# A change to a kernel

A Trainium2 kernel in raw Bass. Each change is traced through the code before it is run; then its result is given, and at the end why.

## The inputs

From the reference program:

~~~python
kernel_name = 'mk_xattn_ffn_d1_seqx_r8_f7d8eb'
~~~

The reference program's inputs, by name, type and shape:

~~~text
x: float32 [32, 56, 128]
ctx_1024: float32 [32, 1500, 128]
mask_BxSxS2_bf1: bool [32, 56, 1500]
L0_xattn_Wk: float32 [128, 128]
L0_xattn_bk: float32 [128]
L0_xattn_Wq: float32 [128, 128]
L0_xattn_bq: float32 [128]
L0_xattn_Wv: float32 [128, 128]
L0_xattn_bv: float32 [128]
L0_xattn_Wo: float32 [128, 128]
L0_xattn_bo: float32 [128]
L0_ffn_gate_w: float32 [128, 8]
L0_ffn_gate_b: float32 [8]
L0_ffn_w1: float32 [8, 128, 512]
L0_ffn_b1: float32 [8, 512]
L0_ffn_w2: float32 [8, 512, 128]
L0_ffn_b2: float32 [8, 128]
~~~

## The kernel

This version passes the check below. Parts that the changes do not touch are left out, as marked.

~~~python
from contextlib import ExitStack
import numpy as np
import concourse.bass as bass
from concourse import mybir
B, S, S2, D = 32, 56, 1500, 128
H, HD = 16, 8
E, FF, TOP_K = 8, 512, 2
CAP = int(1.25 * B * S / E)
SLOT_TILES, SLOT_TILE = 3, 96
SLOTS = SLOT_TILE * SLOT_TILES
PAD = 64
PAIRS = B // 2
GP = 2
GROUPS = PAIRS // GP
GT = GP * 2 * PAD
# ... lines 16 to 22 stand in the diff
REC = D + E + 2
RECS = 3
N_DST = TOP_K * PAIRS * 128
FAR = 8192.0
GONE = -1.0e30
CHUNKS = [(n, 4) for n in range(0, PAIRS, 4)]
KQ = 4
KCH = 25
N_KCH = S2 // KQ // KCH
# ... lines 32 to 38 stand in the diff
SCALE = float(1.0 / np.sqrt(np.float32(HD)))
# ... lines 40 to 46 stand in the diff
def post_order():
    uses = [("kept", 0), ("mean", 0)]
    for g in range(1, GROUPS + 3):
        for kind, t in (("mix", 2 * (g - 2) + 1), ("gate", g - 3), ("wo", g - 2), ("rank", g - 3), ("mix", 2 * (g - 1))):
            if 0 <= t < (PAIRS if kind == "mix" else GROUPS):
                uses.append((kind, t))
    return {use: i for i, use in enumerate(uses)}
RING, POST = act_order(), post_order()
def wait(eng, sem, value):
    if value <= 0:
        return
    eng.wait_ge(sem, value)
def hold(eng, passed):
    eng.sem_inc(passed, 1)
def build(nc, x, ctx_t, ctx, mask, wqk, wvo, consts_b, w1, b1, w2, b2, out):
    f32, bf16, i32, u8 = mybir.dt.float32, mybir.dt.bfloat16, mybir.dt.int32, mybir.dt.uint8
    ALU, ACT, X = mybir.AluOpType, mybir.ActivationFunctionType, mybir.AxisListType.X
    add, sub, mult = ALU.add, ALU.subtract, ALU.mult
    with ExitStack() as stack:
        def sb(name, shape, dt=f32):
            return stack.enter_context(nc.sbuf_tensor(name, shape, dt))
        def sem(name):
            return stack.enter_context(nc.semaphore(name))
        def dram(name, shape, dt=f32):
            return nc.dram_tensor(name, shape, dt, kind="Internal").ap()
        slots_d = dram("slots_d", (E * SLOTS, REC))
        choice_d = dram("choice_d", (N_DST, D))
        sums_d = dram("sums_d", (KQ * B, D))
        ident = sb("ident", [128, 128])
        warm = sb("warm", [128, 512], bf16)
        cb = sb("cb", [128, CB], bf16)
        ident_b, before, valid = cb[:, 0:128], cb[:, CB_BEFORE:CB_BEFORE + 128], cb[:, CB_VALID:CB_VALID + 128]
# ... lines 79 to 87 stand in the diff
        bo_s = wvo_s[:, WVO_BO:WVO]
        b1_s = sb("b1_s", [128, E, FC])
        b2_s = sb("b2_s", [128, E, D])
        xs = sb("xs", [128, PAIRS, D])
        x2 = sb("x2", [128, PAIRS, D])
        ctxT = sb("ctxT", [128, B, 2, PAD])
        m8 = sb("m8", [128, PAIRS, S], u8)
        mc = sb("mc", [128, PAIRS, S], bf16)
        some = sb("some", [128, PAIRS], bf16)
        bias = sb("bias", [128, PAIRS, PAD], bf16)
# ... lines 98 to 101 left out
        quarter = sb("quarter", [B, KQ, D])
        mean = sb("mean", [B, D])
        stat1, mv1 = sb("stat1", [128, GP, 6]), [sb(f"mv1_{i}", [128, GP, 2]) for i in range(2)]
        ve1, rs1, nb1 = (sb(n, [128, GP]) for n in ("ve1", "rs1", "nb1"))
# ... lines 106 to 113 stand in the diff
        probsT = [sb(f"probsT{p}", [128, HP, 128]) for p in range(GP)]
        rden = sb("rden", [128, GP, H])
        y = sb("y", [128, GP, D])
        yT = sb("yT", [128, GT])
# ... lines 118 to 120 left out
        xn2T = sb("xn2T", [128, GT])
# ... lines 122 to 127 left out
        earlier = sb("earlier", [128, E], bf16)
# ... lines 129 to 132 left out
        w1_s = sb("w1_s", [128, E, FF])
        w2_s = sb("w2_s", [128, E, FC, D])
# ... lines 135 to 141 left out
        zeros = sb("zeros", [128, E * SLOTS // 128, REC])
        chosen = sb("chosen", [128, TOP_K, PAIRS, D])
        score_p = stack.enter_context(nc.psum_tensor("score_p", [128, 2, 512], f32))
        bank = [score_p[:, i, :] for i in range(2)]
        bank += [stack.enter_context(nc.psum_tensor(f"bank{i}", [128, 512], f32)) for i in range(2, 8)]
        score_b, probT_b, ring_b, post_b = bank[0:2], bank[2:4], bank[4:6], bank[6:8]
        x_in = [sem(f"x_in{i}") for i in range(3)]
        ctx_in = [sem(f"ctx_in{i}") for i in range(3)]
        wqk_in, mask_in, wvo_in, wb_in, consts_in = (sem(n) for n in ("wqk_in", "mask_in", "wvo_in", "wb_in", "consts_in"))
        mean_done, meanT_ev, slow_dma, slow_step = (sem(n) for n in ("mean_done", "meanT_ev", "slow_dma", "slow_step"))
        slots_cleared, choices_cleared, zeros_done, empties_done = (
            sem(n) for n in ("slots_cleared", "choices_cleared", "zeros_done", "empties_done"))
        passed = {n: sem(f"passed_{n}") for n in ("dve", "pool", "act")}
        const_step, warm_done, one_done, bias_step, bias_done, bias_late, bias_gone, probs_clear, vals_clear = (
# ... lines 156 to 169 stand in the diff
            sem(n) for n in ("top_d", "onehot_d", "gap_d", "ratio_d", "weigh_step", "weigh_d", "taken_d", "earlier_d", "place",
                             "slot_d", "token_d", "lower_d"))
        disp_out = [sem(f"disp_out{i}") for i in range(RECS)]
        w1_in, w2_in = sem("w1_in"), sem("w2_in")
        xg_in = [sem(f"xg_in{e}") for e in range(E)]
        xgT_d, xgT_ev, up_d, hid_a, hid_v = (sem(n) for n in ("xgT_d", "xgT_ev", "up_d", "hid_a", "hid_v"))
        down_d, b2w_d, upper_d, dst_d, ow_d = (sem(n) for n in ("down_d", "b2w_d", "upper_d", "dst_d", "ow_d"))
        comb_out = [sem(f"comb_out{i}") for i in range(2)]
        lower_in = sem("lower_in")
        upper_in = [sem(f"upper_in{c}") for c in range(len(CHUNKS))]
        lower_add, out_d, out_out = (sem(n) for n in ("lower_add", "out_d", "out_out"))
        block = stack.enter_context(nc.Block())
        slots_v = slots_d.rearrange("(e t p) r -> e p t r", t=SLOT_TILES, p=SLOT_TILE)
        choice_v = choice_d.rearrange("(k p n) d -> p k n d", k=TOP_K, p=128)
        w1v = w1.rearrange("e d f -> d e f")
        w2v = w2.rearrange("e (f p) d -> p e f d", p=128)
        def ring(kind, t):
            return ring_b[RING[kind, t] % 2]
        def filled(kind, t):
            return RING[kind, t] + 1
        def post(kind, t):
            return post_b[POST[kind, t] % 2]
        def posted(kind, t):
# ... lines 193 to 200 stand in the diff
            return bank[6 + e % 2][0:SLOT_TILE, D * t:D * (t + 1)]
        def load_upper(eng, c):
            n, size = CHUNKS[c]
            eng.dma_start(chosen[:, 1, n:n + size], choice_v[:, 1, n:n + size]).then_inc(upper_in[c], 16)
# ... lines 205 to 209 left out
        def _(sp):
            sp.dma_start(xs[:, 0:GP, :], x[:, 0:GP, :]).then_inc(x_in[0], 16)
            sp.dma_start(ctxT[:, 0:2 * GP], ctx_t[:, 0:2 * GP]).then_inc(ctx_in[0], 16)
            sp.dma_start(xs[:, GP:2 * GP, :], x[:, GP:2 * GP, :]).then_inc(x_in[1], 16)
# ... lines 214 to 230 stand in the diff
            for e in range(E):
                sp.dma_start(xg[:, e], slots_v[e]).then_inc(xg_in[e], 16)
            sp.wait_ge(comb_out[0], 16 * SLOT_TILES * 4)
            sp.wait_ge(comb_out[1], 16 * SLOT_TILES * 3)
            sp.dma_start(chosen[:, 0], choice_v[:, 0]).then_inc(lower_in, 16)
            sp.wait_ge(comb_out[1], 16 * SLOT_TILES * 4)
            for c in (0, 2):
                load_upper(sp, c)
            for c in (0, 2):
                store(sp, c)
            sp.wait_ge(out_out, 16 * len(CHUNKS))
            sp.wait_ge(slots_cleared, 16)
            sp.wait_ge(choices_cleared, 16 * TOP_K)
        @block.gpsimd
        def _(pool):
            gp = nc.gpsimd
# ... lines 247 to 285 left out
            def add_tokens(t):
                wait(pool, disp_out[t % RECS], 16 * TOP_K * GP * (t // RECS))
                gp.tensor_copy(rec[t % RECS][:, :, TOKEN], token[:, GP * t:GP * (t + 1)]).then_inc(token_d, 1)
            def power2(t):
                pool.wait_ge(ve2_d, t + 1)
                wait(pool, xn2_d, GP * t)
                gp.tensor_tensor(rs2[:], ve2[:], minus_half[:], ALU.pow).then_inc(rs2_d, 1)
# ... lines 293 to 311 left out
            def scatter(t):
                pool.wait_ge(xn2_d, GP * (t + 1))
                pool.wait_ge(lower_d, t + 1)
                pool.wait_ge(token_d, t + 1)
                pool.wait_ge(weigh_d, t + 1)
                pool.wait_ge(slot_d, t + 1)
                hold(pool, passed["pool"])
                if t == 0:
                    pool.wait_ge(slots_cleared, 16)
                for p in range(GP):
                    for k in range(TOP_K):
                        gp.indirect_dma_start(
                            out=slots_d, out_offset=bass.IndirectOffsetOnAxis(ap=slot_i[t % 2][:, k, p:p + 1], axis=0),
                            in_=rec[t % RECS][:, p, :], in_offset=None, bounds_check=E * SLOTS - 1,
                            oob_is_err=False).then_inc(disp_out[t % RECS], 16)
# ... lines 327 to 333 stand in the diff
            means()
            power1(2)
            gp.memset(zeros[:], 0.0).then_inc(zeros_done, 1)
            pool.wait_ge(zeros_done, 1)
            gp.memset(zeros[:, :, TOKEN], FAR).then_inc(empties_done, 1)
            pool.wait_ge(wvo_in, 16)
# ... lines 340 to 354 stand in the diff
                    for t in range(3 * g, min(3 * g + 3, GROUPS)):
                        add_bo(t)
            def send(e, i):
                if e == 0:
                    pool.wait_ge(choices_cleared, 16 * TOP_K)
# ... lines 360 to 370 left out
        def _(act):
            sc = nc.scalar
# ... lines 373 to 377 left out
            sc.activation(rows_kept[:], one_row[0:1, 0:1], ACT.Exp).then_inc(table_in, 1)
            def normalise(t):
                act.wait_ge(nb1_d, t + 1)
                if t:
                    act.wait_ge(ring_d, filled("norm", t - 1))
                for p in range(GP):
                    sc.activation(xn[:, p, :], xs[:, GP * t + p, :], ACT.Identity, bias=nb1[:, p:p + 1],
                                  scale=rs1[:, p:p + 1]).then_inc(xn_d, 1)
            def empty_queries(kind, t):
                act.wait_ge(ring_d, filled(kind, t))
                wait(act, score_d, GP * (t - 1))
# ... lines 389 to 403 stand in the diff
            def empty_norm(t):
                act.wait_ge(ring_d, filled("norm", t))
                if t:
                    act.wait_ge(ring_d, filled("qk" if t > 1 else "q", t - 1))
                sc.activation(xnT[:], ring("norm", t)[:, 0:GT], ACT.Copy).then_inc(ring_ev, 1)
            def empty_v(t):
                if t == 0:
                    act.wait_ge(vals_clear, 3)
                act.wait_ge(ring_d, filled("v", t))
                if t >= 2:
                    act.wait_ge(post_d, posted("mix", GP * (t - 1) - 1))
                for j in range(2):
                    half = slice(PAD * j, PAD * (j + 1))
                    last = sc.activation(vals[t % 2][half, :, :, (HD + 1) * j:(HD + 1) * j + HD],
# ... lines 418 to 420 left out
            def empty_y(t):
                act.wait_ge(ring_d, filled("y", t))
                if t:
                    act.wait_ge(post_d, posted("wo", t - 1))
                sc.activation(yT[:], ring("y", t)[:, 0:GT], ACT.Identity, bias=bv_s).then_inc(ring_ev, 1)
            def empty_moe(t):
                act.wait_ge(ring_d, filled("moe", t))
                if t:
                    act.wait_ge(post_d, posted("gate", t - 1))
                sc.activation(xn2T[:], ring("moe", t)[:, 0:GT], ACT.Copy).then_inc(ring_ev, 1)
            def exponential(n):
                if not 0 <= n < PAIRS:
                    return
                act.wait_ge(sub_d, n + 1)
                heads = probs[n % GP][:, :, 0:KEYS]
                sc.activation(heads, heads, ACT.Exp).then_inc(exp_d, 1)
            def evacuate(u):
                if not 0 <= u < UNITS:
                    return
                n, i = u // 2, u % 2
                act.wait_ge(probT_d, u + 1)
                if n >= 2:
                    act.wait_ge(post_d, posted("mix", n - 2))
                sc.activation(probsT[n % GP][:, 4 * i:4 * i + 4, :].rearrange("a h q -> a (h q)"), probT_b[i][:],
                              ACT.Copy).then_inc(probT_ev, 1)
            def ratios(t):
# ... lines 447 to 505 stand in the diff
                sc.activation(xgT[i][:], bank[4 + i][:, 0:SLOTS], ACT.Copy).then_inc(xgT_ev, 1)
                for f in (0, 2):
                    act.wait_ge(up_d, FC * e + f + 1)
                    sc.activation(hid[i][:, f, :], bank[f][:, 0:SLOTS], ACT.Relu, bias=b1_s[:, e, f:f + 1])\
# ... lines 510 to 518 left out
        def _(dve):
# ... lines 520 to 528 left out
            def statistics1(t):
                dve.wait_ge(tile_in(x_in, t), 16)
                hold(dve, passed["dve"])
                stats(GP * t, xs, stat1, mv1[t % 2], stat1_d, mv1_d, GP * t)
                wait(dve, rs1_d, t)
                ve.tensor_scalar(ve1[:], mv1[t % 2][:, :, 1], 1e-5, None, add).then_inc(ve1_d, 1)
            def shift1(t):
                dve.wait_ge(rs1_d, t + 1)
                wait(dve, xn_d, GP * t)
                ve.scalar_tensor_tensor(nb1[:], mv1[t % 2][:, :, 0], -1.0, rs1[:], mult, mult).then_inc(nb1_d, 1)
# ... lines 539 to 544 left out
            def softmax(n):
                if not 0 <= n < PAIRS:
                    return
                p = n % GP
                heads = score_p[:].rearrange("q i (h k) -> q (i h) k", k=PAD)[:, :, 0:KEYS]
                dve.wait_ge(score_d, n + 1)
                ve.reduce_max(row_max[:, p, :], heads, X).then_inc(max_d, 1)
                wait(dve, probT_d, 2 * n - 2)
                dve.wait_ge(max_d, n + 1)
                ve.tensor_tensor(probs[p][:, :, 0:KEYS], heads, row_max[:, p, :].unsqueeze(2).broadcast_to([128, H, KEYS]),
                                 sub).then_inc(sub_d, 1)
            def divide(n):
                t, p = n // GP, n % GP
                dve.wait_ge(post_d, posted("mix", n))
                heads = post("mix", n)[:, 0:HP * VW].rearrange("q (h d) -> q h d", d=HD + 1)
                ve.reciprocal(rden[:, p, :], heads[:, :, HD]).then_inc(rden_d, 1)
                dve.wait_ge(rden_d, n + 1)
                if t:
                    dve.wait_ge(ring_d, filled("y", t - 1))
                ve.tensor_tensor(y[:, p, :].rearrange("q (h d) -> q h d", d=HD), heads[:, :, 0:HD],
                                 rden[:, p, :].unsqueeze(2).broadcast_to([128, H, HD]), mult).then_inc(post_read, 1)
            def residual(t):
                dve.wait_ge(xbo_d, t + 1)
# ... lines 568 to 573 stand in the diff
                wait(dve, rs2_d, t)
                ve.tensor_scalar(ve2[:], mv2[t % 2][:, :, 1], 1e-5, None, add).then_inc(ve2_d, 1)
            def records(t):
                dve.wait_ge(rs2_d, t + 1)
                wait(dve, disp_out[t % RECS], 16 * TOP_K * GP * (t // RECS))
                hold(dve, passed["dve"])
                for p in range(GP):
                    ve.tensor_scalar(rec[t % RECS][:, p, 0:D], x2[:, GP * t + p, :], mv2[t % 2][:, p, 0:1], rs2[:, p:p + 1],
                                     sub, mult).then_inc(xn2_d, 1)
            def choose(t):
                gates = post("gate", t)
                dve.wait_ge(post_d, posted("gate", t))
# ... lines 586 to 590 left out
                for p in range(GP):
                    last = ve.max_index(top_i[:, p, :], top[:, p, :], gates[:, E * p:E * (p + 1)])
# ... lines 593 to 604 left out
            def slots(t):
# ... lines 606 to 615 left out
                if t >= 2:
                    dve.wait_ge(disp_out[(t - 2) % RECS], 16 * TOP_K * GP * ((t - 2) // RECS + 1))
                with nc.allow_low_precision(reason="slots are whole numbers, summed in float32"):
                    ve.reduce_sum(slot_i[t % 2][:], slot_k[:], X).then_inc(slot_d, 1)
            def mean_column(batches, last):
                dve.wait_ge(post_d, posted("mean", 0))
                n = batches.stop - batches.start
                step = ve.tensor_copy(ctxT[:, batches, :, S], post("mean", 0)[:, batches].unsqueeze(2).broadcast_to([128, n, 2]))
                step.then_inc(meanT_ev, 1)
                if last:
                    dve.wait_ge(meanT_ev, 2)
                    dve.sem_inc(post_read, 1)
# ... lines 628 to 634 stand in the diff
            for i in range(2):
                ve.memset(vals[i][0:PAD, :, :, HD], 1.0)
                last = ve.memset(vals[i][PAD:128, :, :, VW - 1], 1.0)
            last.then_inc(vals_clear, 1)
# ... lines 639 to 644 stand in the diff
            keep(slice(0, GP), 0)
# ... lines 646 to 654 stand in the diff
            ve.tensor_scalar(bias[:, GP:, S], some[:, GP:], GONE, None, mult).then_inc(bias_gone, 1)
            shift1(1)
            softmax(0)
            dve.wait_ge(post_d, posted("kept", 0))
            ve.reduce_sum(rows_kept[:], post("kept", 0)[0:1, 0:PAIRS], X).then_inc(post_read, 1)
            dve.wait_ge(post_read, posted("kept", 0))
            ve.tensor_scalar(all_gone[:], rows_kept[:], B * S - 0.5, None, ALU.is_lt).then_inc(flag_done, 1)
            statistics1(2)
            shift1(2)
            dve.wait_ge(ctx_in[0], 16)
            dve.wait_ge(ctx_in[1], 16)
            mean_column(slice(0, 4 * GP), False)
            statistics1(3)
            softmax(1)
            shift1(3)
# ... lines 670 to 694 stand in the diff
                    ve.tensor_scalar(hid[i][:, f, :], bank[f][:, 0:SLOTS], b1_s[:, e, f:f + 1], 0.0, add, ALU.max)\
                        .then_inc(hid_v, 1)
                dve.wait_ge(xg_in[e], 16)
                wait(dve, comb_out[i], 16 * SLOT_TILES * (e // 2))
                ve.tensor_scalar(upper[:], xg[:, e, :, LOWER], e - 0.5, float(PAIRS * 128), ALU.is_lt, mult)\
# ... lines 700 to 702 left out
                wait(dve, ow_d, SLOT_TILES * e)
# ... lines 704 to 724 left out
        def _(pe):
# ... lines 726 to 739 left out
            def norm(t):
# ... lines 741 to 748 left out
            def project(t):
                pe.wait_ge(ring_ev, filled("norm", t))
                to = take_ring("qk", t)
                project_queries(to)
                project_keys(to, t, GT).then_inc(ring_d, 1)
            def values(t):
                if t == 0:
                    pe.wait_ge(wvo_in, 16)
                pe.wait_ge(meanT_ev, 1 if t < 2 else 2)
                to = take_ring("v", t)
                for b in range(2 * GP):
                    last = mm(to[:, D * b:D * (b + 1)], ctxT[:, 2 * GP * t + b].rearrange("c j k -> c (j k)"),
                              wvo_s[:, 0:D], start=True, stop=True)
# ... lines 762 to 799 stand in the diff
                    return
                p, i = u // 2 % GP, u % 2
                if u == 0:
                    pe.wait_ge(probs_clear, GP)
                pe.wait_ge(exp_d, u // 2 + 1)
                wait(pe, probT_ev, u - 1)
                for h in range(4):
                    hp = 4 * i + h
                    last = tr(probT_b[i][:, 128 * h:128 * (h + 1)],
                              probs[p][:, 2 * hp:2 * hp + 2, :].rearrange("q h k -> q (h k)"), ident[:])
                last.then_inc(probT_d, 1)
            def mix(n):
# ... lines 812 to 817 left out
                for hp in range(HP):
                    for j in range(2):
                        last = mm(to[PAD * j:PAD * (j + 1), VW * hp:VW * (hp + 1)],
# ... lines 821 to 823 left out
            def turn_y(t):
                pe.wait_ge(post_read, posted("mix", GP * t + 1))
                transposes(take_ring("y", t), y).then_inc(ring_d, 1)
            def turn_moe(t):
                pe.wait_ge(xn2_d, GP * (t + 1))
                transposes(take_ring("moe", t), rec[t % RECS]).then_inc(ring_d, 1)
            def output(t):
                pe.wait_ge(ring_ev, filled("y", t))
                to = take_post("wo", t)
                for p in range(GP):
                    last = mm(to[:, 128 * p:128 * (p + 1)], yT[:, 128 * p:128 * (p + 1)], wvo_s[:, D:2 * D],
                              start=True, stop=True)
                last.then_inc(post_d, 1)
            def gate(t):
                pe.wait_ge(ring_ev, filled("moe", t))
                to = take_post("gate", t)
                mm(to[:, 0:GP * E], one_row[:], wvo_s[0:1, WVO_GB:WVO_GB + GP * E], start=True, stop=False,
                   skip_group_check=True)
                for p in range(GP):
                    last = mm(to[:, E * p:E * (p + 1)], xn2T[:, 128 * p:128 * (p + 1)],
                              wvo_s[:, WVO_GATE:WVO_GATE + E], start=False, stop=True, skip_group_check=True)
                last.then_inc(post_d, 1)
            def ranks(t):
# ... lines 847 to 852 left out
                mm(to, valid, earlier[:].unsqueeze(1).broadcast_to([128, GP, E]), start=False, stop=True,
                   skip_group_check=True).then_inc(post_d, 1)
            pe.wait_ge(warm_done, 1)
            keep_warm(WARM_START)
            pe.wait_ge(wqk_in, 16)
            project_keys(take_ring("k", 0), 0, 0).then_inc(ring_d, 1)
            pe.wait_ge(ident_done, 1)
# ... lines 860 to 906 stand in the diff
                for t in range(SLOT_TILES):
                    last = tr(bank[4 + i][:, SLOT_TILE * t:SLOT_TILE * (t + 1)], xg[:, e, t, 0:D],
                              ident[0:SLOT_TILE, 0:SLOT_TILE])
                last.then_inc(xgT_d, 1)
            def expert(e, i):
                if e == 0:
                    pe.wait_ge(w1_in, 16)
                pe.wait_ge(xgT_ev, e + 1)
                wait(pe, hid_a, 2 * e)
                wait(pe, hid_v, 2 * e)
# ... lines 917 to 924 left out
                if e < E - 1:
                    for f in range(FC):
                        pe.wait_ge(hid_v if f % 2 else hid_a, 2 * e + 1 + f // 2)
                        for t in range(SLOT_TILES):
                            last = mm(down(e, t), hid[i][:, f, SLOT_TILE * t:SLOT_TILE * (t + 1)], w2_s[:, e, f, :],
# ... lines 930 to 932 left out
                else:
                    for t in range(SLOT_TILES):
                        for f in range(FC):
                            if t == 0:
                                pe.wait_ge(hid_v if f % 2 else hid_a, 2 * e + 1 + f // 2)
                            last = mm(down(e, t), hid[i][:, f, SLOT_TILE * t:SLOT_TILE * (t + 1)], w2_s[:, e, f, :],
# ... lines 939 to 944 left out
def kernel(x, ctx_1024, mask_BxSxS2_bf1, L0_xattn_Wk, L0_xattn_bk, L0_xattn_Wq, L0_xattn_bq, L0_xattn_Wv,
# ... lines 946 to 949 left out
    def by_pair(a):
        a = np.asarray(a)
        padded = np.zeros((B, PAD, a.shape[2]), a.dtype)
        padded[:, 0:S] = a
        return padded.reshape(PAIRS, 2, PAD, a.shape[2]).transpose(1, 2, 0, 3).reshape(2 * PAD, PAIRS, a.shape[2])
    ctx_1024 = np.asarray(ctx_1024)
    ctx_t = np.zeros((D, B, 2, PAD), ctx_1024.dtype)
    ctx_t[:, :, :, 0:S] = ctx_1024[:, 0:S].transpose(2, 0, 1)[:, :, None]
    p, c = np.arange(128)[:, None], np.arange(128)[None, :]
    row_ok = p % PAD < S
# ... lines 960 to 966 stand in the diff
                          np.broadcast_to(np.tile(np.asarray(L0_ffn_gate_b), GP), (128, GP * E)),
                          np.broadcast_to(np.asarray(L0_xattn_bo), (128, D))], 1)
    consts_b = np.concatenate([p == c, (c > p) & row_ok, (c >= 0) & row_ok, np.arange(S)[None, :] <= p % PAD,
                               np.broadcast_to(np.tile(base, GP), (128, GP * E)), np.ones((128, 128))], 1)\
        .astype(mybir.dt.np(mybir.dt.bfloat16))
# ... lines 972 to 987 left out
    rows = run_bass_kernel_spmd(nc, [feed], core_ids=[0]).results[0]["out"]
    return np.ascontiguousarray(rows.reshape(2, PAD, PAIRS, D).transpose(2, 0, 1, 3).reshape(B, PAD, D)[:, 0:S])
~~~

## The check

Each version is built for the chip and then run in the instruction-level simulator with its race detector on. The run must end, and the outputs must be finite and agree with the reference within bounds. A version can fail by a data race, a semaphore race, a deadlock, NaN or inf, wrong values, a read of memory that it has not written, or a refusal by the build. The simulator fills memory that was never written with NaN and refuses most reads of bytes that still belong to an earlier tile. The race detector takes semaphore waits and drains, with what follows from them, as order. Queue order serves between TensorE's matmuls and transposes, except in the row-tile case below; on another engine it does not order a compute instruction's write after an earlier compute instruction's read, whatever the distance. It also counts as data races, when nothing orders them, two engines on one PSUM bank and 32-partition quadrant, reads included; two matmuls from different row tiles of one tiling mode into one bank and quadrant; and two Pool instructions in which different Q7 cores both read or both write the same 16 partitions, the cores being counted from each operand's start partition. A wait on an engine's compute instruction covers its earlier compute instructions. Most reads of SBUF or PSUM bytes last written under another tensor's name are refused, padding included.

## Change 1, to the kernel above

~~~diff
--- before.py
+++ after.py
@@ -16,7 +16,8 @@
 UNITS = 2 * PAIRS
 KEYS = S + 1
 HP = H // 2
-HALF = H // 2
+SLAB, SLABS = 32, 4
+SH = SLAB // HD
 VW = 2 * (HD + 1)
 FC = FF // 128
 WEIGHT, TOKEN, LOWER = D, D + E, D + E + 1
@@ -32,7 +33,7 @@
 WARM_START, WARM_SLOTS = 11, 20
 CB_BEFORE, CB_VALID, CB_CAUSAL, CB_BASE, CB_ONE = 128, 256, 384, 384 + S, 384 + S + GP * E
 CB = CB_ONE + 128
-WQK_LAST, WQK_HEAD, WQK_EXPERT, WQK_TOKEN = 2 * D + 3, 2 * D + 3 + E, 2 * D + 3 + E + HALF, 2 * D + 3 + 2 * E + HALF
+WQK_LAST, WQK_HEAD, WQK_EXPERT, WQK_TOKEN = 2 * D + 3, 2 * D + 3 + E, 2 * D + 3 + E + SH, 2 * D + 3 + 2 * E + SH
 WQK = WQK_TOKEN + PAIRS
 WVO_GATE, WVO_GB, WVO_BO = 2 * D, 2 * D + E, 2 * D + E + GP * E
 WVO = WVO_BO + D
@@ -40,7 +41,7 @@
 def act_order():
     uses = [("k", 0), ("norm", 0), ("q", 0), ("norm", 1), ("qk", 1), ("v", 0), ("norm", 2), ("qk", 2)]
     for g in range(1, GROUPS + 3):
-        for kind, t in (("moe", g - 3), ("norm", g + 2), ("y", g - 2), ("v", g), ("qk", g + 2)):
+        for kind, t in (("norm", g + 2), ("moe", g - 3), ("v", g), ("y", g - 2), ("qk", g + 2)):
             if 0 <= t < GROUPS:
                 uses.append((kind, t))
     return {use: i for i, use in enumerate(uses)}
@@ -79,9 +80,10 @@
         causal, base_row, one_row_b = cb[:, CB_CAUSAL:CB_CAUSAL + S], cb[0:1, CB_BASE:CB_BASE + GP * E], cb[0:1, CB_ONE:CB]
         wqk_s = sb("wqk_s", [128, WQK])
         bk_s, bv_s = wqk_s[:, 2 * D + 1:2 * D + 2], wqk_s[:, 2 * D + 2:2 * D + 3]
-        last_slot, head_of = wqk_s[:, WQK_LAST:WQK_LAST + E], wqk_s[:, WQK_HEAD:WQK_HEAD + HALF]
+        last_slot, head_of = wqk_s[:, WQK_LAST:WQK_LAST + E], wqk_s[:, WQK_HEAD:WQK_HEAD + SH]
         expert_no, token = wqk_s[:, WQK_EXPERT:WQK_EXPERT + E], wqk_s[:, WQK_TOKEN:WQK]
         bqs = sb("bqs", [128, 1])
+        bk_head = sb("bk_head", [128, SH])
         minus_half, minus_one = sb("minus_half", [128, GP]), sb("minus_one", [128, GP])
         one_row = sb("one_row", [1, 128])
         wvo_s = sb("wvo_s", [128, WVO])
@@ -106,8 +108,7 @@
         xn = sb("xn", [128, GP, D])
         xnT = sb("xnT", [128, GT])
         queries = [sb(f"queries{i}", [128, GT]) for i in range(2)]
-        keys = [sb(f"keys{i}", [128, GT]) for i in range(2)]
-        head_keys = [sb(f"head_keys{i}", [128, HALF, GT]) for i in range(2)]
+        head_keys = [sb(f"head_keys{i}", [128, SH, GT]) for i in range(2)]
         vals = [sb(f"vals{i}", [128, 2 * GP, HP, VW]) for i in range(2)]
         row_max = sb("row_max", [128, GP, H])
         probs = [sb(f"probs{p}", [128, H, PAD]) for p in range(GP)]
@@ -156,14 +157,12 @@
             sem(n) for n in ("const_step", "warm_done", "one_done", "bias_step", "bias_done", "bias_late", "bias_gone",
                              "probs_clear", "vals_clear"))
         table_in = sem("table_in")
-        ident_done, keys_clear, heads_clear = sem("ident_done"), sem("keys_clear"), sem("heads_clear")
+        ident_done, heads_clear, bk_head_done = sem("ident_done"), sem("heads_clear"), sem("bk_head_done")
         flag_step, flag_done, bqs_done = (sem(n) for n in ("flag_step", "flag_done", "bqs_done"))
         stat1_d, mv1_d, ve1_d, rs1_d, nb1_d, xn_d, xbo_d = (
             sem(n) for n in ("stat1_d", "mv1_d", "ve1_d", "rs1_d", "nb1_d", "xn_d", "xbo_d"))
         ring_d, ring_ev, post_d, post_read = (sem(n) for n in ("ring_d", "ring_ev", "post_d", "post_read"))
-        first_keys_d, second_keys_d = sem("first_keys_d"), sem("second_keys_d")
-        head_keys_in = [sem(f"head_keys_in{i}") for i in range(2)]
-        score_d, max_d, sub_d, exp_d = (sem(n) for n in ("score_d", "max_d", "sub_d", "exp_d"))
+        half_d, score_d, max_d, sub_d, exp_d = (sem(n) for n in ("half_d", "score_d", "max_d", "sub_d", "exp_d"))
         probT_d, probT_ev, rden_d, y_d = (sem(n) for n in ("probT_d", "probT_ev", "rden_d", "y_d"))
         stat2_d, mv2_d, ve2_d, rs2_d, xn2_d = (sem(n) for n in ("stat2_d", "mv2_d", "ve2_d", "rs2_d", "xn2_d"))
         top_d, onehot_d, gap_d, ratio_d, weigh_step, weigh_d, taken_d, earlier_d, place, slot_d, token_d, lower_d = (
@@ -193,8 +192,6 @@
             return POST[kind, t] + 1
         def tile_in(sems, t):
             return sems[min(t, 2)]
-        def keys_copied(t):
-            return 16 * H * len(range(2 if t % 2 == 0 else 1, t + 1, 2))
         def down(e, t):
             if e == E - 1:
                 return bank[(4, 5, 7)[t]][0:SLOT_TILE, 0:D]
@@ -214,17 +211,15 @@
             sp.dma_start(ctxT[:, 2 * GP:4 * GP], ctx_t[:, 2 * GP:4 * GP]).then_inc(ctx_in[1], 16)
             sp.dma_start(xs[:, 2 * GP:, :], x[:, 2 * GP:, :]).then_inc(x_in[2], 16)
             sp.dma_start(ctxT[:, 4 * GP:], ctx_t[:, 4 * GP:]).then_inc(ctx_in[2], 16)
-            def spread_keys(t):
-                sp.wait_ge(ring_ev, filled("qk", t))
-                wait(sp, score_d, GP * (t - 1))
-                if t == 1:
-                    sp.wait_ge(heads_clear, 1)
-                for half in range(2):
-                    for h in range(HALF):
-                        rows = slice(PAD * half + HD * h, PAD * half + HD * (h + 1))
-                        sp.dma_start(head_keys[t % 2][rows, h, :], keys[t % 2][rows, :]).then_inc(head_keys_in[t % 2], 16)
-            for t in range(1, GROUPS):
-                spread_keys(t)
+            sp.wait_ge(empties_done, 2)
+            sp.wait_ge(wvo_in, 16)
+            sp.dma_start(slots_d.rearrange("(p a) r -> p a r", p=128), zeros[:]).then_inc(slots_cleared, 16)
+            for k in range(TOP_K):
+                sp.dma_start(choice_v[:, k], chosen[:, 0]).then_inc(choices_cleared, 16)
+            sp.dma_start(b1_s[:], b1).then_inc(wb_in, 16)
+            sp.dma_start(b2_s[:], b2.partition_broadcast(128).rearrange("p (e d) -> p e d", e=E)).then_inc(wb_in, 16)
+            sp.dma_start(w1_s[:], w1v).then_inc(w1_in, 16)
+            sp.dma_start(w2_s[:], w2v).then_inc(w2_in, 16)
             for i in range(RECS):
                 uses = len(range(i, GROUPS, RECS))
                 sp.wait_ge(disp_out[i], 16 * TOP_K * GP * uses)
@@ -327,7 +322,6 @@
             def add_bo(t):
                 gp.tensor_tensor(x2[:, GP * t:GP * (t + 1), :], xs[:, GP * t:GP * (t + 1), :],
                                  bo_s.unsqueeze(1).broadcast_to([128, GP, D]), add).then_inc(xbo_d, 1)
-            gp.memset(head_keys[1][:], 0.0).then_inc(heads_clear, 1)
             power1(0)
             power1(1)
             gp.memset(chosen[:, 0], 0.0).then_inc(empties_done, 1)
@@ -340,15 +334,15 @@
             for i in range(3):
                 pool.wait_ge(x_in[i], 16)
             for g in range(GROUPS + 4):
-                if 0 <= g - 3 < GROUPS:
-                    power2(g - 3)
-                    add_tokens(g - 3)
-                if 0 <= g - 4 < GROUPS:
-                    scatter(g - 4)
                 if 0 <= g + 3 < GROUPS:
                     power1(g + 3)
                 if 0 <= g - 3 < GROUPS:
                     weigh(g - 3)
+                if 0 <= g - 2 < GROUPS:
+                    power2(g - 2)
+                    add_tokens(g - 2)
+                if 0 <= g - 3 < GROUPS:
+                    scatter(g - 3)
                 if 0 <= g - 3 < GROUPS - 1:
                     count(g - 3)
                 if g < 3:
@@ -389,15 +383,12 @@
                 return sc.activation(queries[t % 2][:], ring(kind, t)[:, 0:GT], ACT.Identity, bias=bqs[:], scale=SCALE)
             def empty_keys(kind, t, first):
                 act.wait_ge(ring_d, filled(kind, t))
-                if t >= 3:
-                    act.wait_ge(head_keys_in[t % 2], keys_copied(t - 2))
-                if t == 2:
-                    act.wait_ge(first_keys_d, 1)
-                    act.wait_ge(second_keys_d, 1)
-                    hold(act, passed["act"])
-                return sc.activation(keys[t % 2][:].rearrange("p (b k) -> p b k", k=PAD)[:, :, 0:S],
-                                     ring(kind, t)[:, first:first + 2 * GP * S].rearrange("p (b k) -> p b k", k=S),
-                                     ACT.Identity, bias=bk_s)
+                wait(act, score_d, GP * (t - 1))
+                for h in range(SH):
+                    last = sc.activation(head_keys[t % 2][:, h, :].rearrange("p (b k) -> p b k", k=PAD)[:, :, 0:S],
+                                         ring(kind, t)[:, first:first + 2 * GP * S].rearrange("p (b k) -> p b k", k=S),
+                                         ACT.Identity, bias=bk_head[:, h:h + 1], scale=head_of[:, h:h + 1])
+                return last
             def empty_qk(t):
                 empty_queries("qk", t)
                 empty_keys("qk", t, GT).then_inc(ring_ev, 1)
@@ -447,59 +438,49 @@
                 act.wait_ge(gap_d, t + 1)
                 wait(act, weigh_d, t)
                 sc.activation(ratio[:], gap[:], ACT.Exp).then_inc(ratio_d, 1)
-            act.wait_ge(keys_clear, 2)
             act.wait_ge(wqk_in, 16)
             normalise(0)
+            act.wait_ge(bk_head_done, 1)
             empty_keys("k", 0, 0).then_inc(ring_ev, 1)
             empty_norm(0)
             act.wait_ge(bqs_done, 1)
             empty_queries("q", 0).then_inc(ring_ev, 1)
-            act.wait_ge(ring_ev, filled("k", 0))
-            for h in range(HALF):
-                last = sc.activation(head_keys[0][:, h, 128:GT], keys[0][:, 128:GT], ACT.Copy, scale=head_of[:, h:h + 1])
-            last.then_inc(second_keys_d, 1)
             normalise(1)
             empty_norm(1)
-            exponential(0)
             act.wait_ge(bias_step, 3)
             sc.activation(bias[:, GP:, 0:S], mc[:, GP:, :], ACT.Copy, bias=GONE, scale=-GONE).then_inc(bias_late, 1)
             empty_qk(1)
+            exponential(0)
             empty_v(0)
             normalise(2)
+            evacuate(0)
+            evacuate(1)
             empty_norm(2)
+            exponential(1)
             normalise(3)
-            for g in range(GROUPS + 2):
-                if 1 <= g < GROUPS:
+            empty_qk(2)
+            empty_norm(3)
+            for g in range(1, GROUPS + 3):
+                if 0 <= g - 3 < GROUPS:
+                    empty_moe(g - 3)
+                if 0 <= g < GROUPS:
                     empty_v(g)
+                if 0 <= g - 2 < GROUPS:
+                    empty_y(g - 2)
+                evacuate(4 * (g - 1) + 2)
+                exponential(GP * g)
+                if 0 <= g - 3 < GROUPS:
+                    ratios(g - 3)
                 evacuate(4 * (g - 1) + 3)
+                if 0 <= g + 3 < GROUPS:
+                    normalise(g + 3)
                 if 0 <= g + 2 < GROUPS:
                     empty_qk(g + 2)
-                if 0 <= g - 2 < GROUPS:
-                    empty_moe(g - 2)
+                evacuate(4 * g)
+                evacuate(4 * g + 1)
+                exponential(GP * g + 1)
                 if 0 <= g + 3 < GROUPS:
                     empty_norm(g + 3)
-                exponential(GP * g + 1)
-                evacuate(4 * g)
-                if 0 <= g - 1 < GROUPS:
-                    empty_y(g - 1)
-                if 0 <= g - 2 < GROUPS:
-                    ratios(g - 2)
-                evacuate(4 * g + 1)
-                evacuate(4 * g + 2)
-                exponential(GP * g + 2)
-                if 0 <= g + 4 < GROUPS:
-                    normalise(g + 4)
-                if g == 0:
-                    act.wait_ge(empties_done, 2)
-                    act.dma_start(slots_d.rearrange("(p a) r -> p a r", p=128), zeros[:]).then_inc(slots_cleared, 16)
-                    for k in range(TOP_K):
-                        act.dma_start(choice_v[:, k], chosen[:, 0]).then_inc(choices_cleared, 16)
-                    act.dma_start(b1_s[:], b1).then_inc(wb_in, 16)
-                if g == 1:
-                    act.dma_start(b2_s[:], b2.partition_broadcast(128).rearrange("p (e d) -> p e d", e=E)).then_inc(wb_in, 16)
-                    act.dma_start(w1_s[:], w1v).then_inc(w1_in, 16)
-                if g == 3:
-                    act.dma_start(w2_s[:], w2v).then_inc(w2_in, 16)
             act.wait_ge(wb_in, 32)
             def expert(e, i):
                 act.wait_ge(xgT_d, e + 1)
@@ -568,6 +549,7 @@
                 dve.wait_ge(post_d, posted("wo", t))
                 tiles = x2[:, GP * t:GP * (t + 1), :].rearrange("q p d -> q (p d)")
                 ve.tensor_tensor(tiles, tiles, post("wo", t)[:, 0:GT], add).then_inc(post_read, 1)
+            def statistics2(t):
                 dve.wait_ge(post_read, posted("wo", t))
                 hold(dve, passed["dve"])
                 stats(GP * t, x2, stat2, mv2[t % 2], stat2_d, mv2_d, GP * t)
@@ -628,7 +610,7 @@
             ve.memset(warm[:], 1.0).then_inc(warm_done, 1)
             ve.memset(one_row[:], 1.0).then_inc(one_done, 1)
             for i in range(2):
-                ve.memset(keys[i][:], 0.0).then_inc(keys_clear, 1)
+                ve.memset(head_keys[i][:].rearrange("p h (b k) -> p h b k", k=PAD)[:, :, :, S], 0.0).then_inc(heads_clear, 1)
             for p in range(GP):
                 ve.memset(probs[p][:, :, KEYS:PAD], 0.0).then_inc(probs_clear, 1)
             dve.wait_ge(vals_clear, 2)
@@ -639,6 +621,7 @@
             statistics1(0)
             dve.wait_ge(wqk_in, 16)
             ve.tensor_scalar(bqs[:], wqk_s[:, 2 * D:2 * D + 1], SCALE, None, mult).then_inc(bqs_done, 1)
+            ve.tensor_scalar(bk_head[:], head_of, bk_s, None, mult).then_inc(bk_head_done, 1)
             shift1(0)
             dve.wait_ge(mask_in, 16)
             dve.wait_ge(consts_in, 16)
@@ -646,9 +629,6 @@
             ve.tensor_scalar(bias[:, 0:GP, 0:S], mc[:, 0:GP, :], -1.0, -GONE, add, mult).then_inc(bias_done, 1)
             dve.wait_ge(bias_step, 2)
             ve.tensor_scalar(bias[:, 0:GP, S], some[:, 0:GP], GONE, None, mult).then_inc(bias_done, 1)
-            dve.wait_ge(ring_ev, filled("k", 0))
-            ve.tensor_tensor(head_keys[0][:, :, 0:128], keys[0][:, 0:128].unsqueeze(1).broadcast_to([128, HALF, 128]),
-                             head_of.unsqueeze(2).broadcast_to([128, HALF, 128]), mult).then_inc(first_keys_d, 1)
             statistics1(1)
             keep(slice(GP, PAIRS), 2)
             dve.wait_ge(bias_step, 4)
@@ -670,25 +650,27 @@
             dve.wait_ge(ctx_in[2], 16)
             mean_column(slice(4 * GP, B), True)
             statistics1(4)
-            for g in range(2, GROUPS + 4):
-                softmax(GP * (g - 1))
-                if 0 <= g - 3 < GROUPS:
-                    residual(g - 3)
-                if 0 <= g + 2 < GROUPS:
-                    shift1(g + 2)
-                if 0 <= g - 4 < GROUPS:
-                    slots(g - 4)
-                softmax(GP * (g - 1) + 1)
-                if 0 <= g - 3 < GROUPS:
-                    records(g - 3)
-                if 0 <= g - 2 < GROUPS:
-                    divide(GP * (g - 2))
-                if 0 <= g + 3 < GROUPS:
-                    statistics1(g + 3)
+            for g in range(1, GROUPS + 3):
                 if 0 <= g - 2 < GROUPS:
                     divide(GP * (g - 2) + 1)
+                softmax(GP * g)
                 if 0 <= g - 3 < GROUPS:
                     choose(g - 3)
+                if 0 <= g - 2 < GROUPS:
+                    residual(g - 2)
+                if 0 <= g + 3 < GROUPS:
+                    shift1(g + 3)
+                if 0 <= g - 2 < GROUPS:
+                    statistics2(g - 2)
+                if 0 <= g - 3 < GROUPS:
+                    slots(g - 3)
+                softmax(GP * g + 1)
+                if 0 <= g - 2 < GROUPS:
+                    records(g - 2)
+                if 0 <= g + 4 < GROUPS:
+                    statistics1(g + 4)
+                if 0 <= g - 1 < GROUPS:
+                    divide(GP * (g - 1))
             def expert(e, i):
                 for f in (1, 3):
                     dve.wait_ge(up_d, FC * e + f + 1)
@@ -762,38 +744,39 @@
                 last.then_inc(ring_d, 1)
             def score_heads(i):
                 return score_b[i].rearrange("q (h k) -> q h k", k=PAD)[:, :, 0:KEYS]
-            def lay_bias(n, i):
-                wait(pe, sub_d, n)
-                mm(score_heads(i), ident_b, bias[:, n, 0:KEYS].unsqueeze(1).broadcast_to([128, HALF, KEYS]),
+            def lay_bias(n, i, heads):
+                mm(score_heads(i)[:, heads, :], ident_b,
+                   bias[:, n, 0:KEYS].unsqueeze(1).broadcast_to([128, heads.stop - heads.start, KEYS]),
                    start=True, stop=False, skip_group_check=True)
-            def scores_begin(n):
-                if not 0 <= n < PAIRS:
-                    return
-                if n == 0:
-                    pe.wait_ge(consts_in, 16)
-                    pe.wait_ge(bias_done, 2)
-                if n == GP:
-                    pe.wait_ge(bias_late, 1)
-                    pe.wait_ge(bias_gone, 1)
-                lay_bias(n, 0)
             def scores(n):
                 if not 0 <= n < PAIRS:
                     return
                 t = n // GP
-                if t == 0:
-                    pe.wait_ge(ring_ev, filled("q", 0))
-                    pe.wait_ge(second_keys_d if n else first_keys_d, 1)
-                elif n % GP == 0:
-                    pe.wait_ge(ring_ev, filled("qk", t))
-                    pe.wait_ge(head_keys_in[t % 2], keys_copied(t))
-                lay_bias(n, 1)
-                for j in range(2):
-                    first = 128 * (n % GP) + PAD * j
-                    for i in range(2):
-                        lanes = slice(HALF * HD * i, HALF * HD * (i + 1))
-                        last = mm(score_heads(i)[PAD * j:PAD * (j + 1)], queries[t % 2][lanes, first:first + PAD],
-                                  head_keys[t % 2][lanes, :, first:first + KEYS], start=False, stop=True,
-                                  skip_group_check=True)
+                if n == 0:
+                    pe.wait_ge(consts_in, 16)
+                    pe.wait_ge(bias_done, 2)
+                    pe.wait_ge(heads_clear, 2)
+                if n == GP:
+                    pe.wait_ge(bias_late, 1)
+                    pe.wait_ge(bias_gone, 1)
+                wait(pe, sub_d, n)
+                lay_bias(n, 0, slice(0, 2 * SH))
+                lay_bias(n, 1, slice(0, SH))
+                if n % GP == 0:
+                    pe.wait_ge(ring_ev, filled("qk" if t else "q", t))
+                for half in range(2):
+                    if half:
+                        last.then_inc(half_d, 1)
+                        lay_bias(n, 1, slice(SH, 2 * SH))
+                        pe.wait_ge(half_d, n + 1)
+                    heads = slice(SH * half, SH * (half + 1))
+                    for j in range(2):
+                        first = 128 * (n % GP) + PAD * j
+                        for i in range(2):
+                            lanes = slice(SLAB * (2 * i + half), SLAB * (2 * i + half + 1))
+                            last = mm(score_heads(i)[PAD * j:PAD * (j + 1), heads, :], queries[t % 2][lanes, first:first + PAD],
+                                      head_keys[t % 2][lanes, :, first:first + KEYS], start=False, stop=True,
+                                      skip_group_check=True)
                 last.then_inc(score_d, 1)
             def transpose_probs(u):
                 if not 0 <= u < UNITS:
@@ -860,47 +843,44 @@
             norm(0)
             pe.wait_ge(ring_ev, filled("norm", 0))
             project_queries(take_ring("q", 0)).then_inc(ring_d, 1)
-            scores_begin(0)
             scores(0)
             pe.wait_ge(bias_step, 4)
             mm(post("kept", 0)[0:1, 0:PAIRS], valid[:, 0:1], some[:], start=True, stop=True).then_inc(post_d, 1)
             norm(1)
             project(1)
-            scores_begin(1)
-            scores(1)
             pe.wait_ge(mean_done, 1)
             tr(post("mean", 0)[:, 0:B], mean[:], ident[0:B, 0:B]).then_inc(post_d, 1)
+            scores(1)
+            values(0)
             transpose_probs(0)
-            values(0)
+            transpose_probs(1)
             norm(2)
             project(2)
             for g in range(1, GROUPS + 3):
-                if 0 <= g - 3 < GROUPS:
-                    turn_moe(g - 3)
-                scores_begin(GP * g)
                 if 0 <= g + 2 < GROUPS:
                     norm(g + 2)
                 mix(GP * (g - 2) + 1)
-                transpose_probs(4 * (g - 1) + 1)
+                scores(GP * g)
                 if 0 <= g - 3 < GROUPS:
-                    gate(g - 3)
-                scores(GP * g)
-                if 0 <= g - 2 < GROUPS:
-                    turn_y(g - 2)
+                    turn_moe(g - 3)
                 if 0 <= g < GROUPS:
                     values(g)
                 transpose_probs(4 * (g - 1) + 2)
+                if 0 <= g - 3 < GROUPS:
+                    gate(g - 3)
+                if 0 <= g - 2 < GROUPS:
+                    turn_y(g - 2)
+                transpose_probs(4 * (g - 1) + 3)
+                if 0 <= g + 2 < GROUPS:
+                    project(g + 2)
                 if 0 <= g - 2 < GROUPS:
                     output(g - 2)
-                scores_begin(GP * g + 1)
-                if 0 <= g + 2 < GROUPS:
-                    project(g + 2)
+                scores(GP * g + 1)
                 if 0 <= g - 3 < GROUPS:
                     ranks(g - 3)
-                transpose_probs(4 * (g - 1) + 3)
-                scores(GP * g + 1)
                 mix(GP * (g - 1))
                 transpose_probs(4 * g)
+                transpose_probs(4 * g + 1)
             def transpose_slots(e, i):
                 pe.wait_ge(xg_in[e], 16)
                 wait(pe, xgT_ev, e - 1)
@@ -960,7 +940,7 @@
     base = SLOTS * np.arange(E)[None, :]
     wqk = np.concatenate([np.asarray(L0_xattn_Wq), np.asarray(L0_xattn_Wk), np.asarray(L0_xattn_bq)[:, None],
                           np.asarray(L0_xattn_bk)[:, None], np.asarray(L0_xattn_bv)[:, None],
-                          np.where(row_ok, base + CAP - 0.5, -FAR), p % PAD // HD == np.arange(HALF)[None, :],
+                          np.where(row_ok, base + CAP - 0.5, -FAR), p % SLAB // HD == np.arange(SH)[None, :],
                           np.broadcast_to(np.arange(E)[None, :], (128, E)),
                           p * PAIRS + np.arange(PAIRS)[None, :]], 1).astype(np.float32)
     wvo = np.concatenate([np.asarray(L0_xattn_Wv), np.asarray(L0_xattn_Wo), np.asarray(L0_ffn_gate_w),
~~~

### Trace

1. Hunks in order.
- `HALF` becomes `SLAB, SLABS = 32, 4` and `SH` = 4. The `WQK_*` offsets follow.
- `act_order` takes a new loop order.
- `bk_head` [128,4] is new; `keys` goes; `head_keys` shrinks to [128,4,256].
- `keys_clear`, `first_keys_d`, `second_keys_d` and `head_keys_in` go; `bk_head_done` and `half_d` come.
- SP loses `spread_keys` and gains the clears and weight loads.
- Pool loses the `head_keys[1]` memset; its loop runs `power2(g-2)` and `scatter(g-3)`.
- ACT: `empty_keys` writes `head_keys` directly, and its loop is reordered.
- DVE: `statistics2` is split off, memsets of column S are added, `bk_head` is computed, and the loop is reordered.
- PE: `scores` uses 32-row slabs, and its loop is reordered.
- Host: the `head_of` pattern becomes modulo 32.

2. Is the head mapping right? Bank i, half h, local head k reads lanes `SLAB * (2 * i + half)` onward. For i=1, half=1 that is lanes 96..127, global heads 12..15, and it writes heads 4..7 of bank 1. Softmax flattens `(i h)` to 8+4..8+7 = 12..15. The mask `p % SLAB // HD` gives 0..3 inside a slab. The mapping agrees. Moving operand [32,4,57], output [64,4,57] and stationary [32,64] match.

3. Are the key values right? ACT computes head_of·k + `bk_head`, with `bk_head` = head_of·bk from `ve.tensor_scalar(bk_head[:], head_of, bk_s, None, mult)`. That equals head_of·(k+bk). ACT waits `bk_head_done` before its first use, and DVE waited `wqk_in`. Per-partition bias and scale together are already used in `normalise`.

4. Is any byte of `head_keys` read unwritten? The read is `first:first + KEYS`, with first = 0, 64, 128 or 192 and 57 columns. ACT writes 0..55 of each 64-block, DVE writes column 56, and nobody reads 57..63. PE waits `heads_clear` 2 at n=0. Column 56 stays zero, as ACT never writes it.

5. Can ACT overwrite keys still being read? `wait(act, score_d, GP * (t - 1))`: t=2 asks 2 (pairs 0,1), t=3 asks 4 (pairs 2,3), t=7 asks 12. These are exactly the last readers of slot t%2. The reader side: n=0 waits `filled("q", 0)`=3, which covers k0; n=2 waits `qk` 1.

6. Do the row tiles conflict? Half 0 sends rows 0..31 to bank 0 and rows 64..95 to bank 1; half 1 sends rows 32..63 to bank 0 and rows 96..127 to bank 1. Inside a half the banks differ. Between halves `pe.wait_ge(half_d, n + 1)` follows the increment on the last half-0 matmul. Between pairs, `wait(pe, sub_d, n)` implies softmax n-1, hence `score_d` n. The bias matmul is a full 128-row one, not a row tile of the slabs' mode, so queue order serves beside it.

7. The second `lay_bias` on bank 1 has start=True. Does it ruin heads 0..3? The Trainium skill's PSUM page says such a matmul clears the bits over the bank and quadrants, not the data. Heads 0..3 had their only accumulation in half 0, earlier in queue order, and nothing adds there later. Heads 4..7 get fresh bits, then half 1 adds. Bank 0 gets all eight biases once. `values` likewise starts several column groups in one bank and reads them all. The numbers survive.

8. Is a 32-row slab legal at partition 96? The Trainium skill's TensorE page allows operand starts at 0/32/64/96, with the output start giving the column position. Outputs start at 0 and 64. No refusal follows.

9. Does ring order agree? The table after `qk 2` gives for g=1 norm3, v1, qk3; for g=2 norm4, v2, y0, qk4; for g=3 norm5, moe0, v3, y1, qk5. PE issues norm, turn_moe, values, turn_y, project: the same. ACT does `empty_norm(3)` before the loop, then moe, v, y, qk, norm(g+3): the same sequence. The prologue k0, norm0, q0, norm1, qk1, v0, norm2, qk2 matches too.

10. Post order: PE emits mix(2g-3), gate(g-3), wo(g-2), rank(g-3), mix(2g-2). DVE reads divide, choose, residual, slots, divide. Equal.

11. Prologue liveness. `scores(1)` needs `sub_d` 1 from softmax(0), which needs only pair 0's scores. `values(0)` needs `meanT_ev` 1, behind shift1(2), which needs normalise(1) and power1(2). ACT's `exponential(0)` follows `empty_qk(1)`, whose project(1) comes before `values(0)`. PE's transposes 0 and 1 precede norm(2), and ACT's evacuations precede `empty_norm(2)`. It runs.

12. g=1: ACT `empty_qk(3)` needs `score_d` 4, so scores(3). That needs softmax(2), which asks `probT_d` 2. Before it PE needs `probT_ev` 2 for transpose 3, given by evacuations 0 and 1. `evacuate(3)` precedes `empty_qk(3)`, and PE's transpose 5 asks `probT_ev` 4. No cycle.

13. Middle trip g=3. DVE: softmax(6) asks `probT_d` 10, met by transpose 9 of g=2. choose(0) needs gate(0), from records(0) in DVE g=2. residual(1) needs output(1), whose y1 ACT copies before its ratios. shift1(6) needs power1(6), first in Pool's g=3. Pool's g=2 ended on `power2(0)`, needing `ve2_d` 1 from DVE g=2. slots(0) needs ranks(0), after scores(7), which asks `sub_d` 7 only. records(1) needs power2(1), behind weigh(0), whose ratio ACT gives earlier.

14. Does `scatter(t)` before `count(t)` close a cycle? count is skipped for the last group, so it serves the next group; scatter(0) waits slots(0), which DVE reaches unaided. The bodies of count and weigh are left out, so this rests on their visible placement.

15. Last trips: softmax ends at g=7 with 15, evacuate(31) at g=8, mix(15) and divide(15) at g=9, gate(7), ratios(7), slots(7) and scatter(7) at g=10. Each tile or pair appears once: statistics1 0..4 then 5..7, power1 0..2 then 3..7.

16. `mv2[t % 2]`: `statistics2(t)` rewrites what records(t-2) read. Its wait on `post_read` for `wo` t is an increment by a later DVE instruction, so it covers that read. For mv1, softmax's own `max_d` waits lie between. For `rec`, records(3) asks `disp_out[0]` 64, from scatter(0) in Pool g=3 against DVE g=5.

17. SP: `empties_done` 2 covers `zeros` and `chosen[:, 0]` before they are read. `scatter` waits `slots_cleared`, `send` waits `choices_cleared`, and ACT's `wb_in` 32 matches two loads. Later reuse of `chosen[:, 0]` follows `comb_out`, behind `choices_cleared`. SBUF use shrinks.

18. Weighing: no fault was found. The riskiest access is half 1's slabs entering the banks half 0 used, closed by `pe.wait_ge(half_d, n + 1)`; next is the restarted bank 1, closed because its first heads are already complete. The residual risk is in unseen bodies and the reordered loops. The forecast is a pass.

Verdict before the run: it passes the check (chance of passing: 80 in 100).

### Result

The version passed the check. It also gave the right result on a Trainium2 chip.

## Why change 1 passed

A near version failed with a data race:

~~~text
PsumBankConflict: PSUM bank conflict (core 0): PE WRITE(score_p) and the earlier PE WRITE(score_p) both use PSUM bank 0, partitions 0-31, and nothing orders them: the earlier instruction is PE instruction #18 and engine PE is only synchronized with PE instructions through #15. PSUM collision: two Tensor Engine matmuls from different row tiles (stationary operands at SBUF partitions 0 and 32, tiling mode 32x64) write the same PSUM bank quadrant (partitions 0-63 and 0-63) without ordering. The PE array runs different row tiles of one tiling mode concurrently; on trn2 this is NRT error 1004 (PSUM_COLLISION) at 4 or more fp32 columns per matmul and silently wrong sums at 1-2 columns.
[cut]
~~~

From that version to this one:

~~~diff
--- before.py
+++ after.py
@@ -163,5 +163,5 @@
             sem(n) for n in ("stat1_d", "mv1_d", "ve1_d", "rs1_d", "nb1_d", "xn_d", "xbo_d"))
         ring_d, ring_ev, post_d, post_read = (sem(n) for n in ("ring_d", "ring_ev", "post_d", "post_read"))
-        score_d, max_d, sub_d, exp_d = (sem(n) for n in ("score_d", "max_d", "sub_d", "exp_d"))
+        half_d, score_d, max_d, sub_d, exp_d = (sem(n) for n in ("half_d", "score_d", "max_d", "sub_d", "exp_d"))
         probT_d, probT_ev, rden_d, y_d = (sem(n) for n in ("probT_d", "probT_ev", "rden_d", "y_d"))
         stat2_d, mv2_d, ve2_d, rs2_d, xn2_d = (sem(n) for n in ("stat2_d", "mv2_d", "ve2_d", "rs2_d", "xn2_d"))
@@ -767,5 +767,7 @@
                 for half in range(2):
                     if half:
+                        last.then_inc(half_d, 1)
                         lay_bias(n, 1, slice(SH, 2 * SH))
+                        pe.wait_ge(half_d, n + 1)
                     heads = slice(SH * half, SH * (half + 1))
                     for j in range(2):
~~~

The easy place to break is bank 0 and bank 1 between the two halves of `scores(n)`. For i = 0, `lanes` is partitions 0..31 in half 0 and 32..63 in half 1, and both write bank 0; for i = 1 it is 64..95 and then 96..127, both into bank 1. `heads` picks other columns, but the same partitions 0..63 (j = 0) or 64..127 (j = 1). The PSUM skill page and the message give the rule: different row tiles of one tiling mode must not write one bank and quadrant unordered, and queue order does not order them.

The version keeps the order with `last.then_inc(half_d, 1)` on the last half-0 matmul and `pe.wait_ge(half_d, n + 1)` before half 1. The near version lacks just these lines and the semaphore. Its message names stationary partitions 0 and 32, mode 32x64, bank 0, partitions 0-63: likely the i = 0, j = 0 matmuls of the two halves, going by those values.

From one pair to the next, `wait(pe, sub_d, n)` orders the row tiles, since softmax n-1 waited for `score_d` n. The restarted bias in bank 1 clears bits, not data, and heads 0..3 there are already complete.

The trace in hindsight. The forecast was right. Step 6 decided it, with step 7 for the restarted bank.

Step 13, "Pool's g=2 ended on `power2(0)`", is false: `add_tokens(0)` and the `if g < 3` block follow it. Its "which asks `sub_d` 7 only" is false too: `scores(7)` also waits for `half_d` 8, from its own half-0 matmul.

Step 14, "which DVE reaches unaided", is false: by step 13, `slots(0)` needs PE's ranks(0). No cycle follows from any of these.

Steps 13 and 14 rested on the left-out bodies of weigh, count and most of slots. The pass and the chip run settle the doubt over the reordered loops and the second start in bank 1 for this build.

To carry over. When a matmul is split over more row slabs of the array, list each slab's stationary partitions, bank and output quadrants, and look for a completion wait or an explicit drain between any two different row tiles of one tiling mode that share a bank and quadrant, even where their columns differ.
